# Token scatter and gather on the Pool engine: what stands between the semaphore waits and the indirect DMAs in the routing and combine phases

A Trainium2 kernel in raw Bass, reviewed for correctness before it was run.

## The reference

~~~python
import numpy as np
import jax
import jax.numpy as jnp
def _softmax(x, axis=-1):
    return jax.nn.softmax(x, axis=axis)
def _gelu(x):
    return jax.nn.gelu(x, approximate=True)
def _silu(x):
    return jax.nn.silu(x)
def _sigmoid(x):
    return jax.nn.sigmoid(x)
def _layernorm(x, axis=-1, eps=1e-05):
    m = jnp.mean(x, axis=axis, keepdims=True)
    v = jnp.var(x, axis=axis, keepdims=True)
    return (x - m) / jnp.sqrt(v + eps)
def _scatter_add(tgt, idx, src, axis=0):
    return tgt.at[idx].add(src)
def _segment_sum(src, seg, n):
    return jax.ops.segment_sum(src, seg, n)
kernel_name = 'mk_early_fusion_d1_tok_img768_r4_6bb785'
def setup_inputs(seed: int=0):
    np.random.seed(seed)
    _w = jnp.asarray
    def _rec_inputs():
        import jax
        import jax.numpy as jnp
        _rk = jax.random.key(seed)
        x = 7.57192e-06 + 1.00007 * jax.random.normal(jax.random.fold_in(_rk, 1), (64, 224, 224, 3), jnp.float32)
        txt = -0.000292895 + 0.762493 * jax.random.normal(jax.random.fold_in(_rk, 2), (64, 32, 192), jnp.float32)
        return (x, txt)
    x, txt = _rec_inputs()
    def _L0_tok_setup():
        import jax, jax.numpy as jnp
        import numpy as np
        PATCH, OV, GRID, IMG = (16, 3, 14, 224)
        WIN = PATCH + 2 * OV
        def _window_index():
            starts = np.clip(np.arange(GRID) * PATCH - OV, 0, IMG - WIN)
            return (starts[:, None] + np.arange(WIN)[None, :]).reshape(-1)
        key = jax.random.key(seed)
        k1, k2 = jax.random.split(key)
        x = jax.random.normal(k1, (64, IMG, IMG, 3), dtype=jnp.float32)
        W = jax.random.normal(k2, (WIN * WIN * 3, 192), dtype=jnp.float32) * 0.02
        return {'x': x, 'W': W}
    _L0_tok_all = _L0_tok_setup()
    _L0_tok_in = {k: v for k, v in _L0_tok_all.items() if k in ('W',)}
    del _L0_tok_all
    def _L0_attn_setup():
        import jax, jax.numpy as jnp
        import numpy as np
        NUM_HEADS = 12
        NUM_PROMPT = 7
        NUM_PATCH = 4
        key = jax.random.key(seed)
        k1, k2, k3 = jax.random.split(key, 3)
        B, N, C = (4, 786, 192)
        x = jax.random.normal(k1, (B, N, C), dtype=jnp.float32)
        Wqkv = jax.random.normal(k2, (C, 3 * C), dtype=jnp.float32) * C ** (-0.5)
        Wproj = jax.random.normal(k3, (C, C), dtype=jnp.float32) * C ** (-0.5)
        bproj = jnp.zeros((C,), dtype=jnp.float32)
        return {'x': x, 'Wqkv': Wqkv, 'Wproj': Wproj, 'bproj': bproj}
    _L0_attn_all = _L0_attn_setup()
    _L0_attn_in = {k: v for k, v in _L0_attn_all.items() if k in ('Wqkv', 'Wproj', 'bproj')}
    del _L0_attn_all
    def _L0_ffn_setup():
        import jax, jax.numpy as jnp
        import numpy as np
        B, T, C = (4, 512, 192)
        E, K = (8, 2)
        def _mlp(x, wfc, wproj):
            h = jnp.square(jax.nn.relu(x @ wfc))
            return h @ wproj
        key = jax.random.key(seed)
        ks = jax.random.split(key, 6)
        s = 0.02
        return {'x': jax.random.normal(ks[0], (B, T, C), jnp.float32), 'w_fc_sh': jax.random.normal(ks[1], (C, C), jnp.float32) * s, 'w_proj_sh': jax.random.normal(ks[2], (C, C), jnp.float32) * s, 'w1': jax.random.normal(ks[3], (E, C, C), jnp.float32) * s, 'w2': jax.random.normal(ks[4], (E, C, C), jnp.float32) * s, 'router_w': jax.random.normal(ks[5], (E, C), jnp.float32) * s, 'balance_bias': jnp.zeros((E,), jnp.float32)}
    _L0_ffn_all = _L0_ffn_setup()
    _L0_ffn_in = {k: v for k, v in _L0_ffn_all.items() if k in ('w_fc_sh', 'w_proj_sh', 'w1', 'w2', 'router_w', 'balance_bias')}
    del _L0_ffn_all
    return {'x': x, 'txt': txt, 'L0_tok_W': _L0_tok_in['W'], 'L0_attn_Wqkv': _L0_attn_in['Wqkv'], 'L0_attn_Wproj': _L0_attn_in['Wproj'], 'L0_attn_bproj': _L0_attn_in['bproj'], 'L0_ffn_w_fc_sh': _L0_ffn_in['w_fc_sh'], 'L0_ffn_w_proj_sh': _L0_ffn_in['w_proj_sh'], 'L0_ffn_w1': _L0_ffn_in['w1'], 'L0_ffn_w2': _L0_ffn_in['w2'], 'L0_ffn_router_w': _L0_ffn_in['router_w'], 'L0_ffn_balance_bias': _L0_ffn_in['balance_bias']}
def reference(x, txt, L0_tok_W, L0_attn_Wqkv, L0_attn_Wproj, L0_attn_bproj, L0_ffn_w_fc_sh, L0_ffn_w_proj_sh, L0_ffn_w1, L0_ffn_w2, L0_ffn_router_w, L0_ffn_balance_bias):
    import jax
    import jax.numpy as jnp
    def _L0_tok_ref(x, W):
        import jax, jax.numpy as jnp
        import numpy as np
        PATCH, OV, GRID, IMG = (16, 3, 14, 224)
        WIN = PATCH + 2 * OV
        def _window_index():
            starts = np.clip(np.arange(GRID) * PATCH - OV, 0, IMG - WIN)
            return (starts[:, None] + np.arange(WIN)[None, :]).reshape(-1)
        B, _, _, C = x.shape
        idx = _window_index()
        g = jnp.take(x, idx, axis=1).reshape(B, GRID, WIN, IMG, C)
        g = jnp.take(g, idx, axis=3).reshape(B, GRID, WIN, GRID, WIN, C)
        patches = g.transpose(0, 1, 3, 2, 4, 5).reshape(B, GRID * GRID, WIN * WIN * C)
        return jnp.einsum('bnf,fd->bnd', patches, W)
    def _L0_attn_ref(x, Wqkv, Wproj, bproj):
        import jax, jax.numpy as jnp
        import numpy as np
        NUM_HEADS = 12
        NUM_PROMPT = 7
        NUM_PATCH = 4
        B, N, C = x.shape
        H = NUM_HEADS
        hd = C // H
        A = 1 + NUM_PROMPT
        P = NUM_PATCH
        inner = (N - A) // P
        scale = hd ** (-0.5)
        qkv = (x @ Wqkv).reshape(B, N, 3, H, hd)
        q, k, v = (qkv[:, :, 0], qkv[:, :, 1], qkv[:, :, 2])
        def split_tokens(t):
            aux = jnp.broadcast_to(t[:, None, :A].transpose(0, 1, 3, 2, 4), (B, P, H, A, hd))
            img = t[:, A:].reshape(B, inner, P, H, hd).transpose(0, 2, 3, 1, 4)
            return jnp.concatenate([aux, img], axis=3)
        qf = split_tokens(q) * scale
        kf = split_tokens(k)
        vf = split_tokens(v)
        attn = jnp.einsum('bphqd,bphkd->bphqk', qf, kf)
        attn = jax.nn.softmax(attn, axis=-1)
        out = jnp.einsum('bphqk,bphkd->bphqd', attn, vf)
        out = out.transpose(0, 1, 3, 2, 4).reshape(B, P, A + inner, C)
        aux_out = out[:, :, :A].mean(axis=1)
        img_out = out[:, :, A:].transpose(0, 2, 1, 3).reshape(B, N - A, C)
        y = jnp.concatenate([aux_out, img_out], axis=1)
        return y @ Wproj + bproj
    def _L0_ffn_ref(x, w_fc_sh, w_proj_sh, w1, w2, router_w, balance_bias):
        import jax, jax.numpy as jnp
        import numpy as np
        B, T, C = (4, 512, 192)
        E, K = (8, 2)
        def _mlp(x, wfc, wproj):
            h = jnp.square(jax.nn.relu(x @ wfc))
            return h @ wproj
        Bx, Tx, Cx = x.shape
        shared = _mlp(x, w_fc_sh, w_proj_sh)
        xf = x.reshape(-1, Cx)
        logits = xf.astype(jnp.float32) @ router_w.T
        scores = jax.nn.sigmoid(logits)
        _, idx = jax.lax.top_k(scores + balance_bias, K)
        tw = jnp.take_along_axis(scores, idx, axis=-1)
        tw = tw / (tw.sum(-1, keepdims=True) + 1e-20)
        combine = (jax.nn.one_hot(idx, E, dtype=tw.dtype) * tw[..., None]).sum(1)
        h = jnp.square(jax.nn.relu(jnp.einsum('nc,ech->neh', xf, w1)))
        y = jnp.einsum('neh,ehc->nec', h, w2)
        routed = jnp.einsum('nec,ne->nc', y, combine)
        return shared + routed.reshape(Bx, Tx, Cx)
    h = _L0_tok_ref(x, L0_tok_W)
    h = jnp.concatenate([h, txt], axis=1)
    h = h + _L0_attn_ref(_layernorm(h, axis=-1), L0_attn_Wqkv, L0_attn_Wproj, L0_attn_bproj)
    h = h + _L0_ffn_ref(_layernorm(h, axis=-1), L0_ffn_w_fc_sh, L0_ffn_w_proj_sh, L0_ffn_w1, L0_ffn_w2, L0_ffn_router_w, L0_ffn_balance_bias)
    return h
_drawn_inputs = setup_inputs
def setup_inputs(seed=0):
    import zlib
    import numpy as np
    out = dict(_drawn_inputs(seed))
    spreads = {'L0_attn_bproj': (0.0, 0.1), 'L0_ffn_balance_bias': (0.0, 0.344)}
    factors = {'L0_ffn_w1': 2.69, 'L0_ffn_router_w': 4.032}
    for name, (base, spread) in spreads.items():
        noise = np.random.default_rng([zlib.crc32(name.encode()), seed]).standard_normal(out[name].shape)
        drawn = base * np.exp(spread * noise) if base else spread * noise
        out[name] = jnp.asarray(drawn.astype(out[name].dtype))
    for name, factor in factors.items():
        out[name] = (out[name] * factor).astype(out[name].dtype)
    return out
~~~

## The kernel before

This version passed the check below.

Parts that the change does not touch are left out, as marked.

~~~python
import numpy as np
import concourse.bass as bass
from concourse import mybir
from concourse.alu_op_type import AluOpType as ALU
from contextlib import ExitStack
F32 = mybir.dt.float32
ACT = mybir.ActivationFunctionType
AXX = mybir.AxisListType.X
GRID, IMG, WIN, PATCH, OVERLAP = 14, 224, 22, 16, 3
CH = 192
KC = 96
HEADS, HD = 12, 16
AUX, GROUPS = 8, 4
EPS = 1e-5
SLOTS = 256
def wait(eng, sem, value):
    if isinstance(value, int) and value <= 0:
        return
    eng.wait_ge(sem, value)
def make_identity(nc, ident, n, zeroed, ready):
    nc.gpsimd.memset(ident, 0.0).then_inc(zeroed, 1)
    nc.gpsimd.wait_ge(zeroed, 1)
    nc.gpsimd.affine_select(out=ident, in_=ident, compare_op=ALU.not_equal, fill=1.0, base=0,
                            pattern=[[-1, n]], channel_multiplier=1).then_inc(ready, 1)
def embed_patches(nc, patches, w_tok, h_img):
    chunks, kp, kt, m = patches.shape
    RING = 7
    rounds = chunks // RING
    assert chunks == rounds * RING and m == 128
    with ExitStack() as ctx:
        sb = lambda name, shape: ctx.enter_context(nc.sbuf_tensor(name, shape, F32))
        sem = lambda name: ctx.enter_context(nc.semaphore(name))
# ... lines 33 to 35 left out
        ps = [ctx.enter_context(nc.psum_tensor(f"emb_ps{i}", [m, CH], F32)) for i in range(RING)]
# ... lines 37 to 87 left out
def attention(nc, h_img, txt, w_qkv, w_proj, b_proj, h1_out, x2_out):
    B, n_txt = txt.shape[0], txt.shape[1]
    n_img = h_img.shape[0] // B
    N = n_img + n_txt
    HT = N // 2
    INNER = (N - AUX) // GROUPS
    KEYS = AUX + INNER
    SL = 64
    HC = KC // HD
    PAIRS = HEADS // 2
    VW = 48
    assert B % 4 == 0 and 2 * HT == N and KEYS == SL - 1
    with ExitStack() as ctx:
        sb = lambda name, shape: ctx.enter_context(nc.sbuf_tensor(name, shape, F32))
        sem = lambda name: ctx.enter_context(nc.semaphore(name))
        pb = lambda name, shape: ctx.enter_context(nc.psum_tensor(name, shape, F32))
# ... lines 104 to 139 left out
        pr_v = pw[0:HT, 0:2 * CH].rearrange("p (t c) -> p t c", t=2)
        zeroed, consts, const_in = sem("zeroed_a"), sem("consts_a"), sem("const_in")
        values_zeroed, ones_set = sem("values_zeroed"), sem("ones_set")
        h_in = [sem(f"h_in{i}") for i in range(4)]
# ... lines 144 to 154 left out
        CONSTS = 9
# ... lines 156 to 193 left out
        def _(pool):
            make_identity(nc, ident[:, :], 128, zeroed, consts)
            pool.memset(mhalf[:, :], -0.5).then_inc(consts, 1)
            pool.memset(eps[:, :], EPS).then_inc(consts, 1)
            pool.memset(mask[:, :], 1.0).then_inc(zeroed, 1)
            pool.wait_ge(zeroed, 2)
            pool.affine_select(out=mask[:, :], in_=mask[:, :], compare_op=ALU.is_ge, fill=0.0, base=0,
                               pattern=[[-HD, HC]], channel_multiplier=1).then_inc(zeroed, 1)
            pool.wait_ge(zeroed, 3)
            pool.affine_select(out=mask[:, :], in_=mask[:, :], compare_op=ALU.is_ge, fill=0.0, base=HD - 1,
                               pattern=[[HD, HC]], channel_multiplier=-1).then_inc(consts, 1)
            pool.wait_ge(ones_set, 4)
            for i in range(2):
                v = vbd[i][:, :, :, :, :].rearrange("p t a g v -> p (t a g v)")
                pool.affine_select(out=v, in_=v, compare_op=ALU.not_equal, fill=0.0, base=-(SL - 1),
                                   pattern=[[0, v.shape[1]]], channel_multiplier=1).then_inc(zeroed, 1)
                pool.wait_ge(zeroed, 4 + i)
                last = pool.affine_select(out=v, in_=v, compare_op=ALU.not_equal, fill=0.0, base=-(2 * SL - 1),
                                          pattern=[[0, v.shape[1]]], channel_multiplier=1)
            last.then_inc(consts, 1)
            def rsqrt(b, mv_, var_, rstd_, got, plus, done):
                pool.wait_ge(got, b + 1)
                pool.tensor_tensor(var_[:, :], mv_[:, :, 1], eps[:, :], ALU.add).then_inc(plus, 1)
                pool.wait_ge(plus, b + 1)
                pool.tensor_tensor(rstd_[:, :], var_[:, :], mhalf[:, :], ALU.pow).then_inc(done, 1)
# ... lines 219 to 226 left out
        def _(pe):
            pe.wait_ge(consts, CONSTS)
            pe.wait_ge(const_in, 48)
            def step(k, c):
# ... lines 231 to 316 left out
        def _(act):
            act.wait_ge(consts, CONSTS)
            def step(k, c):
                s = 4 * k + c
# ... lines 321 to 371 left out
        def _(dve):
            dve.memset(oT[KC:KC + 1, :, :], 1.0).then_inc(consts, 1)
            dve.memset(xT[:, :, :, :], 0.0).then_inc(consts, 1)
            for t in range(2):
                dve.memset(prob[t][:, :, :], 0.0).then_inc(consts, 1)
            for i in range(2):
                last = dve.memset(vbd[i][:, :, :, :, :], 0.0)
            last.then_inc(values_zeroed, 1)
            dve.wait_ge(values_zeroed, 1)
            for i in range(2):
                for hh in range(2):
                    dve.memset(vbd[i][64 * hh:64 * hh + 64, :, :, :, 32 + hh], 1.0).then_inc(ones_set, 1)
            dve.wait_ge(consts, CONSTS)
            def step(k, c):
                s = 4 * k + c
# ... lines 387 to 421 left out
                if prev:
                    dve.wait_ge(proj_mm, s)
                    wait(dve, h1_st[(c - 1) % 2], 16 * (2 * k + (c - 1) // 2))
                    dve.tensor_tensor(h1[(c - 1) % 2][:, :, :], pr_v, h[(c - 1) % 4][:, :, :], ALU.add).then_inc(h1_ready, 1)
                if nxt:
                    dve.wait_ge(k_ev, s + 2)
# ... lines 428 to 456 left out
                if cur:
                    dve.wait_ge(ot_ev, s + 1)
                    dve.tensor_reduce(auxs[:, :, :], auxp[:, :, :, :].rearrange("p c g a -> p c a g"), AXX, ALU.add).then_inc(aux_sum, 1)
                    dve.wait_ge(aux_sum, s + 1)
                    dve.tensor_scalar(oT[0:KC, :, 0:AUX], auxs[:, :, :], 1.0 / GROUPS, None, ALU.mult).then_inc(aux_ready, 1)
                if prev:
                    dve.wait_ge(ln2_rstd, s)
                    wait(dve, x2_st[(c - 1) % 2], 16 * (2 * k + (c - 1) // 2))
                    for t in range(2):
                        last = dve.tensor_scalar(x2[(c - 1) % 2][:, t, :], h1[(c - 1) % 2][:, t, :], mv2[:, t, 0:1],
                                                 rstd2[:, t:t + 1], ALU.subtract, ALU.mult)
                    last.then_inc(x2_ready, 1)
            steps(dve, step)
def region_rows(T):
    return T + SLOTS
def shared_expert_and_routing(nc, x2_rows, h1_rows, w_fc, w_pr, router_t, bias, hs_rows, slots, pos_out, weight_out, tiles_out):
    T, E, J = x2_rows.shape[0], router_t.shape[1], 3
    UT = 128 * J
    units = T // UT
    REGION = region_rows(T)
    NT = tiles_out.shape[1]
    MOST = -(-T // SLOTS)
    assert units * UT == T and units >= 8
    I32, BF16 = mybir.dt.int32, mybir.dt.bfloat16
    with ExitStack() as ctx:
        sb = lambda name, shape, dt=F32: ctx.enter_context(nc.sbuf_tensor(name, shape, dt))
        sem = lambda name: ctx.enter_context(nc.semaphore(name))
        pb = lambda name, shape: ctx.enter_context(nc.psum_tensor(name, shape, F32))
        ident = sb("ident_r", [128, 128])
        before = sb("before", [128, 128], BF16)
        ones = sb("ones_r", [128, 128], BF16)
        wup, wdn = sb("wup_s", [KC, 2, CH]), sb("wdn_s", [KC, 2, CH])
        rt = sb("router_sb", [KC, 2, E])
        bal = sb("balance_sb", [128, E])
        eid = sb("eid", [128, J, E])
        carrier = sb("carrier_r", [128, 1])
        x = [sb(f"x_r{i}", [128, J, CH]) for i in range(4)]
        hres = [sb(f"hres{i}", [128, J, CH]) for i in range(2)]
        hs = [sb(f"hs{i}", [128, J, CH]) for i in range(2)]
        xT = sb("xT_r", [KC, 2, UT])
        relu, hT = sb("relu_r", [KC, 2, UT]), sb("hT_r", [KC, 2, UT])
        expo, sig, sel, both = (sb(n, [128, J, E]) for n in ("expo", "sig", "sel", "both"))
        top = sb("top", [128, J, 8])
        topi = sb("topi", [128, J, 8], mybir.dt.uint32)
        pick = [sb(f"pick{i}", [128, 2, J, E]) for i in range(2)]
        mask = [sb(f"mask{i}", [128, J, E], BF16) for i in range(2)]
        prod, prod2 = sb("prod", [128, 2, J, E]), sb("prod2", [128, 2, J, E])
        chosen = sb("chosen", [128, 2, J])
        wsum = sb("wsum", [128, J])
        weight = [sb(f"weight{i}", [128, 2, J]) for i in range(2)]
        start = [sb(f"start{i}", [128, J, E]) for i in range(2)]
        rows = sb("rows", [128, J, E])
        posf = sb("posf", [128, 2, J])
        posi = [sb(f"posi{i}", [128, 2, J], I32) for i in range(2)]
        zrow = sb("zrow", [128, CH])
        count = sb("count", [1, E])
        grid, over = sb("grid", [1, E, MOST]), sb("over", [1, E, MOST])
        ntile, ends, step_e, zeros_e = (sb(n, [1, E]) for n in ("ntile", "ends", "step_e", "zeros_e"))
        tnum = sb("tnum", [1, NT, E])
        past, skip = sb("past", [1, NT, E]), sb("skip", [1, NT, E])
        tbase, texp = sb("tbase", [1, NT]), sb("texp", [1, NT])
        tile_i = sb("tile_i", [1, 2, NT], I32)
        lane = sb("lane", [128, 2], F32)
        padf = sb("padf", [128, 2, E])
        padi = sb("padi", [128, 2 * E], I32)
        tp = pb("tp", [128, 2, 512])
        hp = pb("hp", [128, 2, 512])
        yp = pb("yp", [128, 4, 256])
        lp = pb("lp", [128, 512])
        rp = pb("rp", [128, 512])
        logits = lp[:, 0:J * E]
        rank = rp[:, 0:J * E].rearrange("p (j e) -> p j e", j=J)
        total = rp[:, J * E:2 * J * E].rearrange("p (j e) -> p j e", j=J)
        zeroed, consts, dconsts, w_in = sem("zeroed_r"), sem("consts_r"), sem("dconsts_r"), sem("w_in_r")
        x_in = [sem(f"x_in{i}") for i in range(4)]
        sent = [sem(f"sent{i}") for i in range(4)]
        res_in = [sem(f"res_in{i}") for i in range(2)]
        hs_st = [sem(f"hs_st{i}") for i in range(2)]
        meta_st = [sem(f"meta_st{i}") for i in range(2)]
        x_tr, xT_ev, up_mm, relu_ev, sq_done, lg_mm, exp_ev, rk_mm, dn_mm = (
            sem(n) for n in ("x_tr", "xT_ev_r", "up_mm", "relu_ev", "sq_done", "lg_mm", "exp_ev", "rk_mm", "dn_mm"))
        route, mask_ready, weight_ready, place, summed, pos_ready, hs_ready = (
            sem(n) for n in ("route", "mask_ready", "weight_ready", "place", "summed", "pos_ready", "hs_ready"))
        plan, pad_ready, pad_sent, tiles_ready, tail_st, tiles_st = (
            sem(n) for n in ("plan", "pad_ready", "pad_sent", "tiles_ready", "tail_st", "tiles_st"))
        block = ctx.enter_context(nc.Block())
        ROUTE, PLACE = 11, 5
        CONSTS, DCONSTS, LOADS = 7, 4, 64
        def steps(eng, step):
            whole = (units - 3) // 4
            for c in (-1, 0):
                step(0, c)
            with eng.Fori(0, whole) as k:
                for c in range(1, 5):
                    step(k, c)
            for u in range(4 * whole + 1, units + 1):
                step(whole, u - 4 * whole)
        def is_unit(k, c):
            return not isinstance(k, int) or 0 <= 4 * k + c < units
        def rows_of(a, u):
            return a[bass.ds(u * UT, UT), :].rearrange("(p j) c -> p j c", j=J)
        @block.sync
        def _(sp):
            def load_x(k, c):
                wait(sp, sent[c % 4], 96 * (k + c // 4))
                sp.dma_start(x[c % 4][:, :, :], rows_of(x2_rows, 4 * k + c)).then_inc(x_in[c % 4], 16)
            def step(k, c):
                u = 4 * k + c
                if is_unit(k, c + 2):
                    load_x(k, c + 2)
                if is_unit(k, c + 1):
                    wait(sp, hs_ready, u)
                    sp.dma_start(hres[(c + 1) % 2][:, :, :], rows_of(h1_rows, u + 1)).then_inc(res_in[(c + 1) % 2], 16)
                if is_unit(k, c - 1):
                    i = (c - 1) % 2
                    sp.wait_ge(hs_ready, u)
                    sp.dma_start(rows_of(hs_rows, u - 1), hs[i][:, :, :]).then_inc(hs_st[i], 16)
                    sp.wait_ge(weight_ready, u)
                    sp.dma_start(weight_out[u - 1, :, :], weight[i][:, :, :].rearrange("p k j -> p (k j)")).then_inc(meta_st[i], 16)
                    sp.wait_ge(pos_ready, u)
                    sp.dma_start(pos_out[u - 1, :, :], posi[i][:, :, :].rearrange("p k j -> p (k j)")).then_inc(meta_st[i], 16)
            load_x(0, 0)
            for dst, src in ((wup[:, :, :], w_fc.rearrange("(k p) n -> p k n", p=KC)),
                             (wdn[:, :, :], w_pr.rearrange("(k p) n -> p k n", p=KC)),
                             (rt[:, :, :], router_t.rearrange("(k p) e -> p k e", p=KC)),
                             (bal[:, :], bias.rearrange("(o e) -> o e", o=1).to_broadcast([128, E]))):
                sp.dma_start(dst, src).then_inc(w_in, 16)
            steps(sp, step)
            sp.wait_ge(dconsts, DCONSTS)
            for n in range(E * SLOTS // 128):
                sp.dma_start(slots[E * REGION + n * 128:E * REGION + (n + 1) * 128, :], zrow[:, :]).then_inc(tail_st, 16)
            sp.wait_ge(tiles_ready, 1)
            sp.dma_start(tiles_out.rearrange("(o a) t -> o a t", o=1), tile_i[:, :, :]).then_inc(tiles_st, 16)
            sp.wait_ge(tiles_st, 16)
            sp.wait_ge(tail_st, 16 * (E * SLOTS // 128))
            for i in range(2):
                n = (units + 1 - i) // 2
                sp.wait_ge(hs_st[i], 16 * n)
                sp.wait_ge(meta_st[i], 32 * n)
        @block.gpsimd
        def _(pool):
            make_identity(nc, ident[:, :], 128, zeroed, consts)
            pool.memset(before[:, :], 1.0).then_inc(zeroed, 1)
            pool.wait_ge(zeroed, 2)
            pool.affine_select(out=before[:, :], in_=before[:, :], compare_op=ALU.is_gt, fill=0.0, base=0,
                               pattern=[[1, 128]], channel_multiplier=-1).then_inc(consts, 1)
            pool.iota(eid[:, :, :], pattern=[[0, J], [1, E]], base=0, channel_multiplier=0,
                      allow_small_or_imprecise_dtypes=True).then_inc(consts, 1)
            pool.iota(start[0][:, 0, :], pattern=[[REGION, E]], base=0, channel_multiplier=0,
                      allow_small_or_imprecise_dtypes=True).then_inc(consts, 1)
            pool.iota(lane[:, :], pattern=[[128, 2]], base=0, channel_multiplier=1,
                      allow_small_or_imprecise_dtypes=True).then_inc(consts, 1)
            pool.iota(grid[:, :, :], pattern=[[0, E], [SLOTS, MOST]], base=0, channel_multiplier=0,
                      allow_small_or_imprecise_dtypes=True).then_inc(consts, 1)
            pool.iota(tnum[:, :, :], pattern=[[1, NT], [0, E]], base=0, channel_multiplier=0,
                      allow_small_or_imprecise_dtypes=True).then_inc(consts, 1)
            def step(k, c):
                u = 4 * k + c
                if is_unit(k, c - 1):
                    i = (c - 1) % 4
                    pool.wait_ge(x_in[i], 16 * (k + (c - 1) // 4 + 1))
                    pool.wait_ge(pos_ready, u)
                    pool.wait_ge(consts, 1)
                    for n in range(2):
                        for j in range(J):
                            pool.indirect_dma_start(slots, bass.IndirectOffsetOnAxis(ap=posi[i % 2][:, n, j:j + 1], axis=0),
                                                    x[i][:, j, :], None).then_inc(sent[i], 16)
            steps(pool, step)
            pool.wait_ge(pad_ready, 1)
            pool.wait_ge(dconsts, DCONSTS)
            for n in range(2 * E):
                pool.indirect_dma_start(slots, bass.IndirectOffsetOnAxis(ap=padi[:, n:n + 1], axis=0), zrow[:, :], None)\
                    .then_inc(pad_sent, 16)
            pool.wait_ge(pad_sent, 32 * E)
            for i in range(4):
                pool.wait_ge(sent[i], 96 * ((units + 3 - i) // 4))
        @block.tensor
        def _(pe):
            pe.wait_ge(consts, CONSTS)
            pe.wait_ge(dconsts, DCONSTS)
            pe.wait_ge(w_in, LOADS)
            def step(k, c):
                u = 4 * k + c
                nxt, cur, prev = is_unit(k, c + 1), is_unit(k, c), is_unit(k, c - 1)
                if cur:
                    pe.wait_ge(xT_ev, u + 1)
                    for m in range(2):
                        wait(pe, sq_done, 2 * u - 1 + m)
                        for cc in range(2):
                            last = pe.matmul(hp[0:KC, m, 0:UT], wup[:, cc, m * KC:(m + 1) * KC], xT[:, cc, :],
                                             start=(cc == 0), stop=(cc == 1))
                        last.then_inc(up_mm, 1)
                    wait(pe, exp_ev, u)
                    for j in range(J):
                        for cc in range(2):
                            last = pe.matmul(lp[:, j * E:(j + 1) * E], xT[:, cc, j * 128:(j + 1) * 128], rt[:, cc, :],
                                             start=(cc == 0), stop=(cc == 1))
                    last.then_inc(lg_mm, 1)
                if nxt:
                    pe.wait_ge(x_in[(c + 1) % 4], 16 * (k + (c + 1) // 4 + 1))
                    wait(pe, xT_ev, u + 1)
                    for cc in range(2):
                        for j in range(J):
                            last = pe.transpose(tp[0:KC, cc, j * 128:(j + 1) * 128], x[(c + 1) % 4][:, j, cc * KC:(cc + 1) * KC],
                                                ident[:, :])
                    last.then_inc(x_tr, 1)
                if prev:
                    pe.wait_ge(mask_ready, u)
                    wait(pe, pos_ready, u - 1)
                    m = mask[(c - 1) % 2][:, :, :].rearrange("p j e -> p (j e)")
                    pe.matmul(rp[:, 0:J * E], before[:, :], m, start=True, stop=True)
                    pe.matmul(rp[:, J * E:2 * J * E], ones[:, :], m, start=True, stop=True).then_inc(rk_mm, 1)
                if cur:
                    wait(pe, hs_ready, u)
                    pe.wait_ge(sq_done, 2 * u + 2)
                    for j in range(J):
                        for cc in range(2):
                            last = pe.matmul(yp[:, j, 0:CH], hT[:, cc, j * 128:(j + 1) * 128], wdn[:, cc, :],
                                             start=(cc == 0), stop=(cc == 1))
# ... lines 676 to 698 left out
        def _(dve):
# ... lines 700 to 702 left out
            dve.memset(carrier[:, :], 0.0).then_inc(dconsts, 1)
            dve.wait_ge(consts, CONSTS)
            dve.wait_ge(w_in, LOADS)
            def chain(sem_, before_):
# ... lines 707 to 714 left out
            def choose(k, c):
                u, i = 4 * k + c, c % 2
                dve.wait_ge(exp_ev, u + 1)
                then = chain(route, ROUTE * u)
                then(dve.tensor_scalar(expo[:, :, :], expo[:, :, :], 1.0, None, ALU.add))
                then(dve.reciprocal(sig[:, :, :], expo[:, :, :]))
                then(dve.tensor_tensor(sel[:, :, :], sig[:, :, :],
                                       bal[:, :].rearrange("p (o e) -> p o e", o=1).to_broadcast([128, J, E]), ALU.add))
                dve.memset(carrier[:, :], 0.0)
                for j in range(J):
# ... lines 725 to 735 left out
                wait(dve, rk_mm, u - 1)
                dve.tensor_tensor(mask[i][:, :, :], pick[i][:, 0, :, :], pick[i][:, 1, :, :], ALU.add).then_inc(mask_ready, 1)
                then(dve.tensor_tensor(prod[:, :, :, :], pick[i][:, :, :, :], over_k(sig[:, :, :]), ALU.mult))
                then(dve.tensor_reduce(chosen[:, :, :], prod[:, :, :, :], AXX, ALU.add))
                then(dve.tensor_tensor(wsum[:, :], chosen[:, 0, :], chosen[:, 1, :], ALU.add))
                then(dve.tensor_scalar(wsum[:, :], wsum[:, :], 1e-20, None, ALU.add))
                then(dve.reciprocal(wsum[:, :], wsum[:, :]))
                wait(dve, meta_st[i], 32 * (2 * k + c // 2))
# ... lines 744 to 746 left out
            def find_rows(k, c):
# ... lines 748 to 750 left out
                for j in range(1, J):
                    then(dve.tensor_tensor(start[i][:, j, :], start[i][:, j - 1, :], total[:, j - 1, :], ALU.add))
                then(dve.tensor_tensor(start[1 - i][:, 0, :], start[i][:, J - 1, :], total[:, J - 1, :], ALU.add))
                then(dve.tensor_tensor(rows[:, :, :], rank, start[i][:, :, :], ALU.add))
                then(dve.tensor_tensor(prod2[:, :, :, :], pick[i][:, :, :, :], over_k(rows[:, :, :]), ALU.mult))
                dve.tensor_reduce(posf[:, :, :], prod2[:, :, :, :], AXX, ALU.add).then_inc(summed, 1)
                wait(dve, sent[(c - 2) % 4], 96 * (k + (c - 2) // 4 + 1))
                wait(dve, meta_st[i], 32 * (2 * k + c // 2))
                dve.wait_ge(summed, u + 1)
                dve.tensor_copy(posi[i][:, :, :], posf[:, :, :]).then_inc(pos_ready, 1)
            def step(k, c):
# ... lines 762 to 766 left out
                if is_unit(k, c):
                    dve.wait_ge(dn_mm, u + 1)
                    dve.wait_ge(res_in[c % 2], 16 * (2 * k + c // 2 + 1))
                    wait(dve, hs_st[c % 2], 16 * (2 * k + c // 2))
                    dve.tensor_tensor(hs[c % 2][:, :, :], yp[:, 0:J, 0:CH], hres[c % 2][:, :, :], ALU.add).then_inc(hs_ready, 1)
            steps(dve, step)
            final = start[units % 2]
            then = chain(plan, 0)
            used = final[0:1, 0, :]
            for n in range(2):
                last = dve.tensor_scalar(padf[:, n, :], final[:, 0, :], lane[:, n:n + 1], None, ALU.add)
            then(last)
            dve.tensor_copy(padi[:, :], padf[:, :, :].rearrange("p n e -> p (n e)")).then_inc(pad_ready, 1)
            then(dve.scalar_tensor_tensor(count[:, :], eid[0:1, 0, :], -float(REGION), used, ALU.mult, ALU.add))
            then(dve.tensor_tensor(over[:, :, :], count[:, :].rearrange("o (e j) -> o e j", j=1).to_broadcast([1, E, MOST]),
                                   grid[:, :, :], ALU.is_gt))
            then(dve.tensor_reduce(ntile[:, :], over[:, :, :], AXX, ALU.add))
            then(dve.tensor_tensor_scan(ends[:, :], ntile[:, :], zeros_e[:, :], 0.0, ALU.add, ALU.add))
            then(dve.tensor_scalar(step_e[:, :], ntile[:, :], -float(SLOTS), float(REGION), ALU.mult, ALU.add))
            wide = lambda a: a.rearrange("o (t e) -> o t e", t=1).to_broadcast([1, NT, E])
            then(dve.tensor_tensor(past[:, :, :], tnum[:, :, :], wide(ends[:, :]), ALU.is_ge))
            then(dve.tensor_tensor(skip[:, :, :], past[:, :, :], wide(step_e[:, :]), ALU.mult))
            then(dve.tensor_reduce(tbase[:, :], skip[:, :, :], AXX, ALU.add))
            then(dve.tensor_reduce(texp[:, :], past[:, :, :], AXX, ALU.add))
            then(dve.scalar_tensor_tensor(tbase[:, :], tnum[:, :, 0], float(SLOTS), tbase[:, :], ALU.mult, ALU.add))
            then(dve.tensor_scalar(texp[:, :], texp[:, :], float(E - 1), None, ALU.min))
            dve.tensor_copy(tile_i[:, 0, :], tbase[:, :])
            dve.tensor_copy(tile_i[:, 1, :], texp[:, :]).then_inc(tiles_ready, 1)
def routed_experts(nc, slots, tiles, w_experts, y_slots):
    NT, E = tiles.shape[1], w_experts.shape[0]
    R, I = 4, SLOTS // 128
    I32 = mybir.dt.int32
    rows_max = slots.shape[0] - SLOTS
    with ExitStack() as ctx:
        sb = lambda name, shape, dt=F32: ctx.enter_context(nc.sbuf_tensor(name, shape, dt))
        sem = lambda name: ctx.enter_context(nc.semaphore(name))
        pb = lambda name, shape: ctx.enter_context(nc.psum_tensor(name, shape, F32))
# ... lines 804 to 813 left out
        yp = [pb(f"yp_x{i}", [128, I, 256]) for i in range(2)]
        zeroed, consts, tiles_in = sem("zeroed_x"), sem("consts_x"), sem("tiles_in")
        x_in = [sem(f"x_in_x{i}") for i in range(R)]
        w_in = [sem(f"w_in_x{i}") for i in range(R)]
# ... lines 818 to 833 left out
        def _(pool):
            make_identity(nc, ident[:, :], 128, zeroed, consts)
        @block.sync
        def _(sp):
# ... lines 838 to 855 left out
        def _(pe):
            pe.wait_ge(consts, 1)
            def step(k, c):
                t = R * k + c
# ... lines 860 to 877 left out
                if is_tile(k, c):
                    pe.wait_ge(sq_done, t + 1)
                    wait(pe, y_ev, t - 1)
                    for n in range(I):
                        for cc in range(2):
                            last = pe.matmul(yp[c % 2][:, n, 0:CH], hT[c % 2][:, cc, n * 128:(n + 1) * 128], w[c % R][:, 1, cc, :],
                                             start=(cc == 0), stop=(cc == 1))
                    last.then_inc(dn_mm, 1)
            steps(pe, step)
        @block.vector
        def _(dve):
            def step(k, c):
                t = R * k + c
                if is_tile(k, c + 1):
                    i = (c + 1) % 2
                    dve.wait_ge(relu_ev, t + 2)
                    wait(dve, dn_mm, t)
                    dve.tensor_tensor(hT[i][:, :, :], relu[i][:, :, :], hp[i][0:KC, :, :], ALU.mult).then_inc(sq_done, 1)
                if is_tile(k, c):
                    dve.wait_ge(dn_mm, t + 1)
                    wait(dve, y_st[c % R], 16 * (k + c // R))
                    dve.tensor_copy(y[c % R][:, :, :], yp[c % 2][:, :, 0:CH]).then_inc(y_ev, 1)
            steps(dve, step)
        @block.scalar
        def _(act):
            act.wait_ge(tiles_in, 16)
            def step(k, c):
                t = R * k + c
                if is_tile(k, c + 2):
                    act.wait_ge(x_tr, t + 3)
                    wait(act, up_mm, t + 1)
                    act.activation(xT[c % 2][:, :, :], tp[c % 2][0:KC, :, :], ACT.Copy).then_inc(xT_ev, 1)
                if is_tile(k, c + 1):
                    act.wait_ge(up_mm, t + 2)
                    wait(act, sq_done, t)
                    act.activation(relu[(c + 1) % 2][:, :, :], hp[(c + 1) % 2][0:KC, :, :], ACT.Relu).then_inc(relu_ev, 1)
                if is_tile(k, c):
                    row = act.value_load(tile_i[0:1, 0, bass.ds(t, 1)], min_val=0, max_val=rows_max)
                    act.wait_ge(y_ev, t + 1)
                    act.dma_start(y_slots[bass.ds(row, SLOTS), :].rearrange("(p i) c -> p i c", i=I), y[c % R][:, :, :])\
                        .then_inc(y_st[c % R], 16)
            steps(act, step)
            for i in range(R):
                act.wait_ge(y_st[i], 16 * ((NT + R - 1 - i) // R))
def combine_experts(nc, hs_rows, y_slots, pos, weight, out_rows):
    T, J = hs_rows.shape[0], 3
    UT = 128 * J
    units = T // UT
    I32 = mybir.dt.int32
    with ExitStack() as ctx:
        sb = lambda name, shape, dt=F32: ctx.enter_context(nc.sbuf_tensor(name, shape, dt))
        sem = lambda name: ctx.enter_context(nc.semaphore(name))
        hs = [sb(f"hs_c{i}", [128, J, CH]) for i in range(4)]
        y = [sb(f"y_c{i}", [128, 2, J, CH]) for i in range(4)]
        ps = [sb(f"pos_c{i}", [128, 2, J], I32) for i in range(4)]
        ws = [sb(f"weight_c{i}", [128, 2, J]) for i in range(4)]
        meta_in = [sem(f"meta_in{i}") for i in range(4)]
        hs_in = [sem(f"hs_in{i}") for i in range(4)]
        y_in = [sem(f"y_in{i}") for i in range(4)]
        out_st = [sem(f"out_st{i}") for i in range(4)]
        first, second = sem("first_added"), sem("second_added")
        block = ctx.enter_context(nc.Block())
        def steps(eng, step):
            for c in range(4):
                step(0, c)
            with eng.Fori(1, units // 4) as k:
                for c in range(4):
                    step(k, c)
            for c in range(units % 4):
                step(units // 4, c)
        def rows_of(a, u):
            return a[bass.ds(u * UT, UT), :].rearrange("(p j) c -> p j c", j=J)
        @block.sync
        def _(sp):
            def step(k, c):
                u = 4 * k + c
                wait(sp, second, 4 * k + c - 3)
                sp.dma_start(ps[c][:, :, :].rearrange("p k j -> p (k j)"), pos[u, :, :]).then_inc(meta_in[c], 16)
                sp.dma_start(ws[c][:, :, :].rearrange("p k j -> p (k j)"), weight[u, :, :]).then_inc(meta_in[c], 16)
                wait(sp, out_st[c], 16 * k)
                sp.dma_start(hs[c][:, :, :], rows_of(hs_rows, u)).then_inc(hs_in[c], 16)
            steps(sp, step)
        @block.gpsimd
        def _(pool):
            def step(k, c):
                u = 4 * k + c
                pool.wait_ge(meta_in[c], 32 * k + 32)
                wait(pool, second, u - 3)
                pool.wait_ge(meta_in[0], 32)
                for n in range(2):
                    for j in range(J):
                        pool.indirect_dma_start(y[c][:, n, j, :], None, y_slots,
                                                bass.IndirectOffsetOnAxis(ap=ps[c][:, n, j:j + 1], axis=0)).then_inc(y_in[c], 16)
            steps(pool, step)
        @block.vector
        def _(dve):
            def step(k, c):
                u = 4 * k + c
                dve.wait_ge(hs_in[c], 16 * k + 16)
                dve.wait_ge(meta_in[c], 32 * k + 32)
                dve.wait_ge(y_in[c], 96 * k + 96)
                for n, done in ((0, first), (1, second)):
                    if n:
                        dve.wait_ge(first, u + 1)
                    for j in range(J):
                        last = dve.scalar_tensor_tensor(hs[c][:, j, :], y[c][:, n, j, :], ws[c][:, n, j:j + 1], hs[c][:, j, :],
                                                        ALU.mult, ALU.add)
                    last.then_inc(done, 1)
            steps(dve, step)
        @block.scalar
        def _(act):
            def step(k, c):
                u = 4 * k + c
                act.wait_ge(second, u + 1)
                act.dma_start(rows_of(out_rows, u), hs[c][:, :, :]).then_inc(out_st[c], 16)
            steps(act, step)
            for c in range(4):
                act.wait_ge(out_st[c], 16 * ((units + 3 - c) // 4))
def program(nc, patches, w_tok, txt, w_qkv, w_proj, b_proj, w_fc, w_pr, w_experts, router_t, bias, out):
    B, N = out.shape[0], out.shape[1]
    h_img = nc.dram_tensor("h_img_dram", (patches.shape[0] * 128, CH), F32, kind="Internal").ap()
    h1 = nc.dram_tensor("h1_dram", (B * N, CH), F32, kind="Internal").ap()
    x2 = nc.dram_tensor("x2_dram", (B * N, CH), F32, kind="Internal").ap()
    embed_patches(nc, patches, w_tok, h_img)
    images = lambda a: a.rearrange("(b t p) c -> b p t c", t=2, p=N // 2)
    attention(nc, h_img, txt, w_qkv, w_proj, b_proj, images(h1), images(x2))
    T, E, units = B * N, router_t.shape[1], B * N // 384
    slot_rows = E * region_rows(T) + E * SLOTS
    tiles = -(-(2 * T + E * (SLOTS - 1)) // SLOTS)
    hs = nc.dram_tensor("hs_dram", (T, CH), F32, kind="Internal").ap()
    slots = nc.dram_tensor("slots_dram", (slot_rows, CH), F32, kind="Internal").ap()
    y_slots = nc.dram_tensor("y_slots_dram", (slot_rows, CH), F32, kind="Internal").ap()
    pos = nc.dram_tensor("pos_dram", (units, 128, 6), mybir.dt.int32, kind="Internal").ap()
    weight = nc.dram_tensor("weight_dram", (units, 128, 6), F32, kind="Internal").ap()
    tile_list = nc.dram_tensor("tile_list_dram", (2, tiles), mybir.dt.int32, kind="Internal").ap()
    shared_expert_and_routing(nc, x2, h1, w_fc, w_pr, router_t, bias, hs, slots, pos, weight, tile_list)
    routed_experts(nc, slots, tile_list, w_experts, y_slots)
    combine_experts(nc, hs, y_slots, pos, weight, out.rearrange("b n c -> (b n) c"))
def patch_columns(x):
    starts = np.clip(np.arange(GRID) * PATCH - OVERLAP, 0, IMG - WIN)
    idx = (starts[:, None] + np.arange(WIN)[None, :]).reshape(-1)
    B = x.shape[0]
    g = np.take(np.take(x, idx, axis=1), idx, axis=2).reshape(B, GRID, WIN, GRID, WIN, 3)
    g = g.transpose(0, 1, 3, 2, 4, 5).reshape(B * GRID * GRID // 128, 128, 12, 121)
    return np.ascontiguousarray(g.transpose(0, 3, 2, 1))
# ... lines 1023 to 1025 left out
def kernel(**inputs):
# ... lines 1027 to 1030 left out
    N = GRID * GRID + n_txt
# ... lines 1032 to 1039 left out
    args = [nc.dram_tensor(n, v.shape, mybir.dt.from_np(v.dtype), kind="ExternalInput").ap() for n, v in arrays.items()]
    out = nc.dram_tensor("out_dram", (B, N, CH), F32, kind="ExternalOutput").ap()
# ... lines 1042 to 1044 left out
~~~

## The change

Before each group of six indirect DMAs, the Pool engine used to pass an extra wait that was already satisfied. The change replaces it with a tiny Pool `tensor_tensor` into a scratch column, so that a real engine instruction takes the preceding loop-valued wait and the indirect DMAs follow it. Routing feeds this add from the existing `lane` constant. Combine gets its own zeroed column and a semaphore that covers the memset. The scratch result is never used, so the numerical output is meant to stay the same.

~~~diff
--- before.py
+++ after.py
@@ -516,8 +516,9 @@
         past, skip = sb("past", [1, NT, E]), sb("skip", [1, NT, E])
         tbase, texp = sb("tbase", [1, NT]), sb("texp", [1, NT])
         tile_i = sb("tile_i", [1, 2, NT], I32)
         lane = sb("lane", [128, 2], F32)
+        pcarrier = sb("pcarrier", [128, 1])
         padf = sb("padf", [128, 2, E])
         padi = sb("padi", [128, 2 * E], I32)
         tp = pb("tp", [128, 2, 512])
         hp = pb("hp", [128, 2, 512])
@@ -615,9 +616,9 @@
                 if is_unit(k, c - 1):
                     i = (c - 1) % 4
                     pool.wait_ge(x_in[i], 16 * (k + (c - 1) // 4 + 1))
                     pool.wait_ge(pos_ready, u)
-                    pool.wait_ge(consts, 1)
+                    pool.tensor_tensor(pcarrier[:, :], lane[:, 0:1], lane[:, 1:2], ALU.add)
                     for n in range(2):
                         for j in range(J):
                             pool.indirect_dma_start(slots, bass.IndirectOffsetOnAxis(ap=posi[i % 2][:, n, j:j + 1], axis=0),
                                                     x[i][:, j, :], None).then_inc(sent[i], 16)
@@ -930,8 +931,10 @@
         hs = [sb(f"hs_c{i}", [128, J, CH]) for i in range(4)]
         y = [sb(f"y_c{i}", [128, 2, J, CH]) for i in range(4)]
         ps = [sb(f"pos_c{i}", [128, 2, J], I32) for i in range(4)]
         ws = [sb(f"weight_c{i}", [128, 2, J]) for i in range(4)]
+        zero, pcarrier = sb("zero_c", [128, 1]), sb("pcarrier_c", [128, 1])
+        zeroed = sem("zeroed_c")
         meta_in = [sem(f"meta_in{i}") for i in range(4)]
         hs_in = [sem(f"hs_in{i}") for i in range(4)]
         y_in = [sem(f"y_in{i}") for i in range(4)]
         out_st = [sem(f"out_st{i}") for i in range(4)]
@@ -958,13 +961,15 @@
                 sp.dma_start(hs[c][:, :, :], rows_of(hs_rows, u)).then_inc(hs_in[c], 16)
             steps(sp, step)
         @block.gpsimd
         def _(pool):
+            pool.memset(zero[:, :], 0.0).then_inc(zeroed, 1)
+            pool.wait_ge(zeroed, 1)
             def step(k, c):
                 u = 4 * k + c
                 pool.wait_ge(meta_in[c], 32 * k + 32)
                 wait(pool, second, u - 3)
-                pool.wait_ge(meta_in[0], 32)
+                pool.tensor_tensor(pcarrier[:, :], zero[:, :], zero[:, :], ALU.add)
                 for n in range(2):
                     for j in range(J):
                         pool.indirect_dma_start(y[c][:, n, j, :], None, y_slots,
                                                 bass.IndirectOffsetOnAxis(ap=ps[c][:, n, j:j + 1], axis=0)).then_inc(y_in[c], 16)
~~~

## The check

The check is the build for the chip, then a run in the instruction-level simulator with its race detector on. The run must end, and the outputs must be finite and agree with the reference within bounds. The ways it can end:

A. it passes
B. a data race: two accesses to the same memory (SBUF, PSUM or DRAM) that nothing orders, a PSUM bank conflict among them
C. a semaphore race: a wait that different increments can meet, or an increment or clear that is not ordered with a wait and can change what the wait sees
D. deadlock or hang: instructions wait on each other for ever, whether the build finds the cycle, the simulator stops, or the run times out
E. NaN or inf turns up in an output or on the way
F. wrong values: finite, but they differ from the reference by more than the check allows
G. a read of memory that was never written or still holds another tile's data, or an access out of bounds
H. the build refuses the kernel: no space, an operand or instruction that the hardware rules do not allow, or a check of the builder such as low-precision accumulation
I. the chip stops the program with an error

## The review, before the run

**What the removed waits ordered.** `pool.wait_ge(consts, 1)` and `pool.wait_ge(meta_in[0], 32)` were already met when reached. In routing, `pos_ready` comes from DVE, which first passes `dve.wait_ge(consts, CONSTS)`. In combine, `meta_in[c]` for the first trip follows `meta_in[0]`, and later trips are past it. No ordering of payload data is lost with them.

**Reads of `lane`.** Pool writes `lane` with an `iota` and reads it on the same engine with no direct wait.
- The seven `consts` increments are ident, before, eid, start, lane, grid and tnum, which equals `CONSTS = 7`.
- DVE waits for all seven before any `pos_ready` increment.
- Pool's first active trip is k=0, c=1, and it waits `pos_ready >= 1`, so `lane` is complete by then. Safe.

**Reads of `zero` in combine.** The memset increments `zeroed`, and `pool.wait_ge(zeroed, 1)` follows before the first step. Safe, and no uninitialised bytes are read.

**Offsets and payload for the DMAs.** The waits on `x_in[i]` and `pos_ready`, or on `meta_in[c]` and `second`, still stand in Pool's program before the indirect DMAs. They now precede the add rather than the DMA directly. Pool both runs the add and generates the descriptors, so the stream should still hold the DMAs back. The counts of 96 per unit on `sent` and `y_in` are unchanged.

**Writes of `pcarrier`: least trust.** There is one buffer per phase, written every trip by `pool.tensor_tensor(pcarrier[:, :], ...)` with no `then_inc`. Two successive writes need an ordering, so the chains matter.
- Routing, unit v: the add waits `pos_ready >= v+1`. `find_rows(v)` waits on `sent[(c - 2) % 4]`, which is the scatter of unit v-2. Even if a finished DMA proved that the add issued before it had finished, that covers the add of v-2, not v-1.
- `x_in` for unit v follows `sent` of unit v-4, which is older still.
- Combine, unit u: `second >= u-3` shows that unit u-4 was consumed, again not u-1. `meta_in[c]` for unit u does not depend on the previous add either.
- No other Pool compute instruction inside these loops raises a semaphore, so no later completion stands in for the missing increment.

Adjacent adds are therefore separated only by program order on Pool. The kernel elsewhere does not rely on that. `dve.memset(vbd[i]..., 0.0)` followed by memsets of 1.0 over the same bytes is a plain write after write on one engine. It still gets `last.then_inc(values_zeroed, 1)` and `dve.wait_ge(values_zeroed, 1)`.

The DVE `carrier` looks similar but differs: the `route` chain signals and waits on later DVE completions between two of its writes. A detector that wants a semaphore between same-engine writes would report `pcarrier` at the second active routing trip, units 0 and 1. The values written are identical, so no output could reveal it.

**Other checks.**
- Build: `rsqrt` already runs Pool `tensor_tensor` on narrow fp32 columns behind loop-valued waits. All operands are in SBUF, and the new buffers are a few bytes per partition plus one semaphore.
- Deadlock: no wait is added except on the memset's own increment. None seen.
- Semaphores: `zeroed_c` has one increment and one waiter. Safe.
- Numerics: `pcarrier` has no reader. Unchanged.

**What would make it pass.** If the detector accepts in-order execution on one engine as ordering for two writes, nothing else in the change is at fault.

Chances: A 37, B 55, C 1, D 2, E 0, F 1, G 1, H 2, I 1.

Forecast: B

## The result

The version failed with a data race.

~~~text
RaceCondition: Single-core race (core 0)
WRITE(pcarrier) without proper synchronization with prior op WRITE(pcarrier) which is Pool instruction #282, but this WRITE is only synchronized with Pool instructions through #281.
Prior Instruction I-3402 :  PL TensorTensor wait:S[pos_ready]>=R[Pool_tmp_3399] out=[dt.float32@pcarrier_set:[[1, 128], [1, 1]]] in=[dt.float32@lane_set:[[2, 128], [1, 1]], dt.float32@lane_set+1:[[2, 128], [1, 1]]] op=AluOpType.add 
Current Instruction I-3425 :  PL TensorTensor wait:S[pos_ready]>=R[Pool_tmp_3422] out=[dt.float32@pcarrier_set:[[1, 128], [1, 1]]] in=[dt.float32@lane_set:[[2, 128], [1, 1]], dt.float32@lane_set+1:[[2, 128], [1, 1]]] op=AluOpType.add 
~~~

## The repair

A later version passed the same check. Against the failing version:

~~~diff
--- before.py
+++ after.py
@@ -511,19 +511,19 @@
         zrow = sb("zrow", [128, CH])
         count = sb("count", [1, E])
         grid, over = sb("grid", [1, E, MOST]), sb("over", [1, E, MOST])
         ntile, ends, step_e, zeros_e = (sb(n, [1, E]) for n in ("ntile", "ends", "step_e", "zeros_e"))
         tnum = sb("tnum", [1, NT, E])
         past, skip = sb("past", [1, NT, E]), sb("skip", [1, NT, E])
         tbase, texp = sb("tbase", [1, NT]), sb("texp", [1, NT])
         tile_i = sb("tile_i", [1, 2, NT], I32)
         lane = sb("lane", [128, 2], F32)
-        pcarrier = sb("pcarrier", [128, 1])
+        units_begun = sem("units_begun")
         padf = sb("padf", [128, 2, E])
         padi = sb("padi", [128, 2 * E], I32)
         tp = pb("tp", [128, 2, 512])
         hp = pb("hp", [128, 2, 512])
         yp = pb("yp", [128, 4, 256])
         lp = pb("lp", [128, 512])
         rp = pb("rp", [128, 512])
         logits = lp[:, 0:J * E]
         rank = rp[:, 0:J * E].rearrange("p (j e) -> p j e", j=J)
@@ -611,19 +611,19 @@
                       allow_small_or_imprecise_dtypes=True).then_inc(consts, 1)
             pool.iota(tnum[:, :, :], pattern=[[1, NT], [0, E]], base=0, channel_multiplier=0,
                       allow_small_or_imprecise_dtypes=True).then_inc(consts, 1)
             def step(k, c):
                 u = 4 * k + c
                 if is_unit(k, c - 1):
                     i = (c - 1) % 4
                     pool.wait_ge(x_in[i], 16 * (k + (c - 1) // 4 + 1))
                     pool.wait_ge(pos_ready, u)
-                    pool.tensor_tensor(pcarrier[:, :], lane[:, 0:1], lane[:, 1:2], ALU.add)
+                    pool.sem_inc(units_begun, 1)
                     for n in range(2):
                         for j in range(J):
                             pool.indirect_dma_start(slots, bass.IndirectOffsetOnAxis(ap=posi[i % 2][:, n, j:j + 1], axis=0),
                                                     x[i][:, j, :], None).then_inc(sent[i], 16)
             steps(pool, step)
             pool.wait_ge(pad_ready, 1)
             pool.wait_ge(dconsts, DCONSTS)
             for n in range(2 * E):
                 pool.indirect_dma_start(slots, bass.IndirectOffsetOnAxis(ap=padi[:, n:n + 1], axis=0), zrow[:, :], None)\
@@ -926,20 +926,19 @@
     units = T // UT
     I32 = mybir.dt.int32
     with ExitStack() as ctx:
         sb = lambda name, shape, dt=F32: ctx.enter_context(nc.sbuf_tensor(name, shape, dt))
         sem = lambda name: ctx.enter_context(nc.semaphore(name))
         hs = [sb(f"hs_c{i}", [128, J, CH]) for i in range(4)]
         y = [sb(f"y_c{i}", [128, 2, J, CH]) for i in range(4)]
         ps = [sb(f"pos_c{i}", [128, 2, J], I32) for i in range(4)]
         ws = [sb(f"weight_c{i}", [128, 2, J]) for i in range(4)]
-        zero, pcarrier = sb("zero_c", [128, 1]), sb("pcarrier_c", [128, 1])
-        zeroed = sem("zeroed_c")
+        units_begun = sem("units_begun_c")
         meta_in = [sem(f"meta_in{i}") for i in range(4)]
         hs_in = [sem(f"hs_in{i}") for i in range(4)]
         y_in = [sem(f"y_in{i}") for i in range(4)]
         out_st = [sem(f"out_st{i}") for i in range(4)]
         first, second = sem("first_added"), sem("second_added")
         block = ctx.enter_context(nc.Block())
         def steps(eng, step):
             for c in range(4):
                 step(0, c)
@@ -956,25 +955,23 @@
                 u = 4 * k + c
                 wait(sp, second, 4 * k + c - 3)
                 sp.dma_start(ps[c][:, :, :].rearrange("p k j -> p (k j)"), pos[u, :, :]).then_inc(meta_in[c], 16)
                 sp.dma_start(ws[c][:, :, :].rearrange("p k j -> p (k j)"), weight[u, :, :]).then_inc(meta_in[c], 16)
                 wait(sp, out_st[c], 16 * k)
                 sp.dma_start(hs[c][:, :, :], rows_of(hs_rows, u)).then_inc(hs_in[c], 16)
             steps(sp, step)
         @block.gpsimd
         def _(pool):
-            pool.memset(zero[:, :], 0.0).then_inc(zeroed, 1)
-            pool.wait_ge(zeroed, 1)
             def step(k, c):
                 u = 4 * k + c
                 pool.wait_ge(meta_in[c], 32 * k + 32)
                 wait(pool, second, u - 3)
-                pool.tensor_tensor(pcarrier[:, :], zero[:, :], zero[:, :], ALU.add)
+                pool.sem_inc(units_begun, 1)
                 for n in range(2):
                     for j in range(J):
                         pool.indirect_dma_start(y[c][:, n, j, :], None, y_slots,
                                                 bass.IndirectOffsetOnAxis(ap=ps[c][:, n, j:j + 1], axis=0)).then_inc(y_in[c], 16)
             steps(pool, step)
         @block.vector
         def _(dve):
             def step(k, c):
                 u = 4 * k + c
~~~

## Which parts matter

Each of these was run through the same check:

- only the part of the repair at lines 965 to 966 (from `pool.memset(zero[:, :], 0.0).then_inc(zeroed, 1)`) of the failing version: failed with a data race, as before

## Why

**The fault.** The change put one Pool write into every trip of the routing loop:

`pool.tensor_tensor(pcarrier[:, :], lane[:, 0:1], lane[:, 1:2], ALU.add)`

All trips write the same column `pcarrier`, and the instruction has no `then_inc`. No semaphore therefore records that one trip's write has finished before the next trip's write starts. The detector does not accept program order on Pool as ordering between two writes of the same bytes.

**How the message comes about.** Both named instructions read `lane`, so they belong to the routing phase. Both wait on a register value of `pos_ready`. Plain integers are passed to the peeled steps, so both instructions sit in the `Fori` body, at different `c`.

The first active Pool trip is k=0, c=1, which scatters unit 0. The next is c=2, which scatters unit 1.
- The second add waits for `x_in[1]` at 16, a load that needs no scatter, and for `pos_ready` at 2.
- Behind `pos_ready` stands DVE, which passed `dve.wait_ge(consts, CONSTS)`. The seventh `consts` increment is the `tnum` iota, the last Pool compute instruction before the first add.
- DVE's own wait on `sent` for unit 1 has the value 96 * (0 + (1 - 2) // 4 + 1) = 0, so it asks nothing of Pool.

The second add therefore knows of Pool's work through the `tnum` iota and no further. That fits "only synchronized with Pool instructions through #281", with #282 as the add of unit 0, if bare waits, register instructions and loop control are not numbered. The full numbering cannot be counted, because parts of Pool's program are left out.

**What the repair does.** In routing, `pool.sem_inc(units_begun, 1)` replaces the add, and `pcarrier` goes. The new instruction names no memory, so the reported pair no longer exists. This removes the racing accesses themselves and does not hide them. Nothing waits on `units_begun`, so it orders nothing, and nothing is left that needs it.

Combine gets the same replacement. There, `pool.tensor_tensor(pcarrier[:, :], zero[:, :], zero[:, :], ALU.add)` has the same shape: one buffer, no increment, and `second` at u-3 says nothing of the previous add. By the same reasoning it would race, but no run shows it, because the check stopped in routing.

Dropping the memset of `zero` and its wait follows from that, since nothing reads `zero` once the add is gone. Applied alone, it failed with a data race as before. That memset, guarded by `zeroed`, was never the fault.

**What is not settled.** No run repairs routing alone, so whether combine's add fails by itself is open. Keeping the add, giving it an increment, and waiting for that increment before the next add would also order the writes (not run). Whether the scratch add or the `sem_inc` was needed at all beyond the earlier satisfied wait is not shown beyond that the version with the old wait passed and so did the repaired one.

## On a chip

Probably only the checker objects: every trip of a phase writes the same value (in routing the sum of the two `lane` columns), and nothing reads `pcarrier`. The Trainium skill's page "GPSIMD Engine Reference" says that consecutive Pool instructions do not order different cores against each other, but that each core finishes its share before it starts the next; here each core rewrites only its own partitions. This rests on the code and that page, not on a chip run.

## The review in hindsight

The review forecast B and named the buffer, the phase and the missing increment. The deciding step was asking which earlier Pool completion each wait proves: "that covers the add of v-2, not v-1". It supported this with the kernel's own habit around `values_zeroed`, where two successive memsets on DVE are separated by an increment and a wait. It also kept the DVE `carrier` apart, because its chain waits on later DVE completions.

It predicted a report "at the second active routing trip, units 0 and 1". The message does not name the trip, but the waits of units 0 and 1 fit the numbers #281 and #282.

One step could have been sharper. For unit 1 the wait on `sent` has the value 0, so not even an older scatter helps, and the known Pool work ends at the `tnum` iota. Working that out would have tied the report to that trip more firmly. It would not have settled the doubt behind the 37 given to a pass, because the rule the detector applies to two writes by one engine still had to be inferred.

## What to carry to other kernels

When a dummy engine instruction is added to a loop on Pool or DVE, treat its scratch output as a real buffer: each trip writes it again, and the race detector wants that write ordered with the last one even on the same engine and with equal values. For each such write, name the wait or explicit drain that proves the previous trip's write complete; one that proves only a write two trips back, or only the set-up code, is not enough. If only a place in the instruction stream is needed, an instruction that touches no memory leaves no scratch write to order, as the repaired version shows.
